# A change to a kernel

A Trainium2 kernel in raw Bass. Each change is traced through the code before it is run; then its result is given, and at the end why.

## The inputs

From the reference program:

~~~python
kernel_name = 'mk_adaln_d1_jaxref_r4_6d898b'
~~~

The reference program's inputs, by name, type and shape:

~~~text
L0_attn_x: float32 [2, 2048, 256]
L0_attn_qkv_w: float32 [768, 256]
L0_attn_qkv_b: float32 [768]
L0_attn_proj_w: float32 [256, 256]
L0_attn_proj_b: float32 [256]
L0_ffn_gate_w: float32 [8, 256]
L0_ffn_gate_b: float32 [8]
L0_ffn_expert_bias: float32 [8]
L0_ffn_w1: float32 [8, 256, 1024]
L0_ffn_b1: float32 [8, 1024]
L0_ffn_w2: float32 [8, 1024, 256]
L0_ffn_b2: float32 [8, 256]
L0_c: float32 [2, 256]
L0_wmod: float32 [256, 1536]
~~~

## The kernel

This version passes the check below. Parts that the changes do not touch are left out, as marked.

~~~python
from contextlib import ExitStack
import numpy as np
import concourse.bass as bass
from concourse import mybir
ALU = mybir.AluOpType
ACT = mybir.ActivationFunctionType
AX = mybir.AxisListType.X
F32 = mybir.dt.float32
F32R = mybir.dt.float32r
I32 = mybir.dt.int32
U32 = mybir.dt.uint32
P = 128
B, N, D = 2, 2048, 256
H, HD = 16, 16
F, E = 1024, 8
T = B * N // P
TB = N // P
KD = D // P
# ... lines 19 to 23 left out
HEADS = 4
UNITS = B * H // HEADS
CH = 512
CHUNKS = N // CH
STEPS = UNITS * CHUNKS
ROWS = 50
DEN = HEADS * N // P
FT = 256
NT = (B * N) // FT + E - 1
# ... lines 33 to 36 left out
def open_sem(ctx, nc, stage):
    return lambda name: ctx.enter_context(nc.semaphore(f"{stage}_{name}"))
def open_mem(ctx, nc, stage):
    sb = lambda name, shape, dt=F32: ctx.enter_context(nc.sbuf_tensor(f"{stage}_{name}", shape, dt))
    ps = lambda name, shape, dt=F32: ctx.enter_context(nc.psum_tensor(f"{stage}_{name}", shape, dt))
    return sb, ps
def front(nc, g):
    LOTS = 4
    ROUND = B * CHUNKS
    STORES = g.qk_stores
    with ExitStack() as ctx:
        sem = open_sem(ctx, nc, "front")
        sb, ps = open_mem(ctx, nc, "front")
# ... lines 50 to 64 left out
        ones = sb("ones", [P, P])
# ... lines 66 to 69 left out
        st = sb("st", [P, TB, 6])
        rT = sb("rT", [TB, P])
# ... lines 72 to 77 left out
        turned = [g.KS[:].rearrange("p a (u t n) -> p a u t n", u=2, t=2)[:, i] for i in range(2)]
# ... lines 79 to 82 left out
        inverse_rows = [psv[0:TB, 0, 0:P], psx[0:TB, 1, 256:256 + P]]
        s_c, s_wa, s_wb, s_wq, s_cols = sem("s_c"), sem("s_wa"), sem("s_wb"), sem("s_wq"), sem("s_cols")
        s_wp = sem("s_wp")
        s_x = [sem(f"s_x{i}") for i in range(LOTS)]
# ... lines 87 to 118 left out
        def _(sp):
            xd = g.x.rearrange("b (t p) d -> p (b t) d", p=P)
            def load_x(i):
                lot = slice(i * T // LOTS, (i + 1) * T // LOTS)
# ... lines 123 to 166 left out
        def _(pool):
            nc.gpsimd.memset(g.ident[:], 0.0).then_inc(set_up, 1)
            pool.wait_ge(set_up, 1)
            nc.gpsimd.affine_select(out=g.ident[:], in_=g.ident[:], compare_op=ALU.not_equal, fill=1.0, base=0,
                                    pattern=[[-1, P]], channel_multiplier=1).then_inc(set_up, 1)
            nc.gpsimd.memset(ones[:], 1.0 / D).then_inc(set_up, 1)
# ... lines 173 to 175 left out
            for n, (at, col) in enumerate(((0, 0), (64, 0), (32, 1), (96, 1))):
                pool.wait_ge(minus_set, n + 1)
                nc.gpsimd.memset(minus[at:at + HD, col:col + 1], -1.0).then_inc(minus_set, 1)
# ... lines 179 to 184 left out
        def _(act):
            act.wait_ge(s_c, 16)
            nc.scalar.activation(cs[:, 0, :], cT[:].rearrange("p k b -> p (k b)"), ACT.Exp, scale=-1.0).then_inc(s_exp, 1)
            def row(b):
                act.wait_ge(squared, b + 1)
                nc.scalar.activation(g.sd[:, 0, b * TB:(b + 1) * TB], g.sd[:, 1, b * TB:(b + 1) * TB], ACT.Sqrt
# ... lines 191 to 245 left out
        def _(dve):
            n_small = [0]
            def then(ins):
                n_small[0] += 1
                ins.then_inc(small, 1)
                dve.wait_ge(small, n_small[0])
# ... lines 252 to 255 left out
            def statistics(b, first, last):
                for t in range(first, last):
                    if t % (T // LOTS) == 0:
                        dve.wait_ge(s_x[(b * TB + t) // (T // LOTS)], 16)
                    ins = nc.vector.bn_stats(st[:, t, :], g.X[:, b * TB + t, :])
                ins.then_inc(stats, 1)
            def aggregate(b):
                dve.wait_ge(stats, 2 * b + 2)
                for t in range(TB):
                    ins = nc.vector.bn_aggr(g.mv[:, b * TB + t, :], st[:, t, :])
                ins.then_inc(aggregated, 1)
                dve.wait_ge(aggregated, b + 1)
                nc.vector.tensor_scalar_add(g.sd[:, 1, b * TB:(b + 1) * TB], g.mv[:, b * TB:(b + 1) * TB, 1], EPS
                                            ).then_inc(squared, 1)
            def invert(b):
                part = slice(b * TB, (b + 1) * TB)
# ... lines 272 to 279 left out
            def spread_scale(b):
                for k in range(KD):
                    last = nc.vector.tensor_scalar_mul(spread[:, k, b, :], ones[:], scale[:, k, b:b + 1])
                last.then_inc(spread_set, 1)
            def make_weights(b, n):
                dve.wait_ge(x_products, n)
                mean = psx[:].rearrange("p a n -> p (a n)")[:, 0:QKV]
                for k in range(KD):
                    last = nc.vector.scalar_tensor_tensor(wf[b][:, k, :], wq[:, k, :], scale[:, k, b:b + 1], mean,
                                                          ALU.mult, ALU.subtract)
# ... lines 290 to 295 left out
            def first_row():
                dve.wait_ge(inverses, 1)
                dve.wait_ge(set_up, 2)
                for t in range(CH // P):
                    last = nc.vector.tensor_scalar(diagonal[:, t, :], g.ident[:], g.rs[:, t:t + 1], float(D),
                                                   ALU.mult, ALU.mult)
# ... lines 302 to 336 left out
            for q in range(ROUND):
# ... lines 338 to 372 left out
                if q == 6:
# ... lines 374 to 378 left out
                    nc.vector.scalar_tensor_tensor(g.K[0][:], g.K[0][:].bitcast(F32), minus[:, 1:2], first_keys,
                                                   ALU.mult, ALU.add)
                    dve.wait_ge(high_queries, 1)
                    nc.vector.scalar_tensor_tensor(g.QM[0][:], g.QM[0][:].bitcast(F32), minus[:, 0:1], g.QS[:],
                                                   ALU.mult, ALU.add)
        @block.tensor
        def _(pe):
# ... lines 386 to 388 left out
            at = 384
            for j in range(2):
                for m in range(KD):
                    for k in range(KD):
                        last = nc.tensor.matmul(psx[:, 1, at:at + B], wmod_a[:, k, j * D + m * P:j * D + (m + 1) * P],
                                                csT[:, k, :], start=k == 0, stop=k == KD - 1)
                    at += B
# ... lines 396 to 409 left out
            def inverse_row(b):
                pe.wait_ge(inverses, b + 1)
                nc.tensor.matmul(inverse_rows[b], g.rs[:, b * TB:(b + 1) * TB], g.ident[:],
# ... lines 413 to 447 left out
            nc.tensor.matmul(psq[:, 1, 1, :], ones[:], diagonal.rearrange("p t n -> p (t n)"), start=True, stop=True
# ... lines 449 to 481 left out
def load_keys(eng, g, stage, unit, done):
    rows = g.qkT[1, bass.ds(unit * 4 * HD, 4 * HD), :].rearrange("(a h e) n -> h e a n", a=2, h=2)
    for hh in range(2):
        for at in (0, HD, 2 * HD):
            eng.dma_start(stage[64 * hh + at:64 * hh + at + HD, :, :], rows[hh]).then_inc(done, 16)
def load_queries(eng, g, unit, c, done):
    rows = g.qkT[0, bass.ds(unit * 4 * HD, 4 * HD), c * CH:(c + 1) * CH].rearrange("(a h e) n -> h e a n", a=2, h=2)
    for hh in range(2):
        for at in (0, HD, 2 * HD):
            eng.dma_start(g.QS[64 * hh + at:64 * hh + at + HD, :, :], rows[hh]).then_inc(done, 16)
# ... lines 492 to 511 left out
def attention(nc, g):
# ... lines 513 to 527 left out
    with ExitStack() as ctx:
        sem = open_sem(ctx, nc, "att")
        sb, ps = open_mem(ctx, nc, "att")
# ... lines 531 to 577 left out
        def pair_tile(s, at):
            return FIRST + (PAIR_TILES + 1) * s + at + 1
        def pair_bank(r, at):
            return (FIRST + (PAIR_TILES + 1) * r + at) % 2
        def pair_number(s, at, shift):
            return PAIR_TILES + 2 * EARLY + PAIR_TILES * s + at - (1 if at > shift else 0) + 1
# ... lines 584 to 601 left out
        def _(sp):
# ... lines 603 to 605 left out
            def fill_rows(s):
                size = g.hs.shape[0] * g.hs.shape[1] // (STEPS * P)
                part = g.hs.rearrange("(n p r) d -> n p (r d)", n=STEPS, p=P)[bass.ds(s, 1)].rearrange("o p x -> (o p) x")
                sp.dma_start(part.rearrange("p (a x) -> p a x", x=512),
                             zero[:].unsqueeze(1).to_broadcast([P, size // 512, 512])).then_inc(filled, 16)
            def load_first_heads():
                sp.wait_ge(g.inverses_out, 16 * 4 * (UNITS // B))
                for c in range(CHUNKS):
                    for dst, src in ((g.KS[:], g.outs_of), (g.scales[0], g.scales_of)):
# ... lines 615 to 637 left out
            load_keys(sp, g, g.KS, 1, keys_in)
# ... lines 639 to 646 left out
            def step(it, r, last):
# ... lines 648 to 655 left out
                if r in (CHUNKS, BODY) and not (last and r == CHUNKS):
                    hold(keys_split, 2 * (2 * it + r // CHUNKS))
                    load_keys(sp, g, g.KS, 2 * it + 1 + r // CHUNKS, keys_in)
# ... lines 659 to 684 left out
        def _(pool):
# ... lines 686 to 700 left out
            nc.gpsimd.memset(g.KS[:], -1.0).then_inc(stage_set, 1)
# ... lines 702 to 729 left out
            def split_keys(unit, i):
# ... lines 731 to 734 left out
                nc.gpsimd.tensor_copy(K[i][:], g.KS[:]).then_inc(high_keys, 1)
                pool.wait_ge(high_keys, unit)
                pool.sem_inc(g.tick_pool)
                low_keys(nc, pool, K[i], g.KS, keys_split, 2 * (unit - 1))
# ... lines 739 to 744 left out
            def step(it, r, last):
# ... lines 746 to 754 left out
                if last and r == CHUNKS + 2:
                    pool.wait_ge(g.first_in, 16 * 2 * CHUNKS)
                    for c in range(CHUNKS):
                        cols = slice(c * CH, (c + 1) * CH)
                        nc.gpsimd.tensor_mul(g.KS[:, :, cols], g.KS[:, :, cols], g.scales[0][:, :, cols]
# ... lines 760 to 767 left out
            for b in range(B):
                gate = g.mod[:, b:b + 1, 0, :]
                nc.gpsimd.tensor_mul(g.wpg[:, b, :, :], wp, gate.to_broadcast([P, KD, D])).then_inc(weights_gated, 1)
            pool.wait_ge(vector_set, B)
            for b in range(B):
                x = g.X[:, b * TB:(b + 1) * TB, :]
                nc.gpsimd.tensor_add(x, x, g.gated[:, b:b + 1, :].to_broadcast([P, TB, D]))
# ... lines 775 to 777 left out
        def _(pe):
# ... lines 779 to 799 left out
            def next_pair(s, r, it, last, at, ahead, n):
                shift = shift_at(r, last)
                number = pair_number(s, at, shift)
                if at == shift + 2:
                    pe.wait_ge(shifts_out, s + 2)
                else:
                    pe.wait_ge(maxima, number - (1 if at == shift + 1 else 2) + AHEAD)
                pair_product(pair_bank(r, at), r + ahead, it, n)
# ... lines 808 to 814 left out
            def value_products(s, r, it, j, half):
                if half == 0:
                    pe.wait_ge(exps, score_tile(s, HEADS * j + HEADS - 1) + HELD)
                if j == 0 and half == 0:
# ... lines 819 to 821 left out
                cols = slice(half * CH // 2, (half + 1) * CH // 2)
                for h in range(HEADS):
                    last = nc.tensor.matmul(PV[32 * h:32 * h + VW, cols], VU[r // CHUNKS % 2][:, j, h, :],
                                            probs[:, j % SLOTS, h, cols], start=j == 0 and half == 0,
                                            stop=j == KT - 1 and half == 1, tile_position=(0, 32 * h))
                if half == 1:
# ... lines 828 to 891 left out
                act.wait_ge(pv_groups, steps_done(s + 1))
                if r >= 2:
                    act.wait_ge(g.stored[r % 2], OUTS * (4 * it + r // 2))
                nc.scalar.copy(g.sums[:, r % 2, :], PV[:]).then_inc(sums_out, 1)
            over_steps(act, step)
        @block.vector
        def _(dve):
            def reduce_pair(number, bank, r, n):
                qt, ab, kc = n // 8, n // 4 % 2, n % 4
                at = HEADS * qt + 2 * ab
                dve.wait_ge(max_products, number)
                nc.vector.reduce_max(mx[:, r % 2, at:at + 2, kc], PM[bank][:], AX).then_inc(maxima, 1)
            def row_maximum(s, r, pairs):
                if not (isinstance(s, int) and s == 0):
                    dve.wait_ge(shifts_ready, s)
                dve.wait_ge(maxima, pairs + AHEAD)
                nc.vector.reduce_max(m16[:], mx[:, r % 2, :, :], AX).then_inc(row_maxima, 1)
            dve.sem_inc(maxima, AHEAD)
            for n in range(PAIR_TILES):
                reduce_pair(n + 1, n % 2, 0, n)
            row_maximum(0, 0, PAIR_TILES)
            for n in range(2 * EARLY):
                reduce_pair(PAIR_TILES + 2 + n, (PAIR_TILES + 1 + n) % 2, 1, n)
            def invert(it, done):
                unit = 2 * it + done - 1
                dve.wait_ge(g.den_in, 16 * (unit + 1))
                dve.wait_ge(g.inverses_out, 16 * 4 * unit)
                dve.sem_inc(g.tick_dve)
                nc.vector.reciprocal(g.inv[:], g.den[:]).then_inc(g.inverted, 1)
            def step(it, r, last):
                s = BODY * it + r
                final = last and r == BODY - 1
                issued = 0
                for j in range(KT):
                    for ab in range(2):
                        ahead = 1 if j < KT - EARLY else 2
                        if ahead == 1 and not final or ahead == 2 and not (last and r >= BODY - 2):
                            n = 2 * (j + EARLY) + ab if ahead == 1 else 2 * (j - KT + EARLY) + ab
                            reduce_pair(pair_tile(s, issued), pair_bank(r, issued), r + ahead, n)
                            issued += 1
                    if j == KT - EARLY - 1 and not final:
                        row_maximum(s + 1, r + 1, PAIR_TILES * (s + 2))
                    if j == SHIFT_GROUP and not final:
                        issued += 1
                    if j == SHIFT_GROUP and r in (CHUNKS, BODY):
                        invert(it, r // CHUNKS)
            over_steps(dve, step)
            gated = [0]
            def then(ins):
                gated[0] += 1
                ins.then_inc(gating, 1)
                dve.wait_ge(gating, gated[0])
            dve.wait_ge(queries_split, 2 * (STEPS - 1))
            for b in range(B):
                mod = g.mod[:, b, :, :]
                nc.vector.tensor_scalar_add(mod[:, 2, :], mod[:, 2, :], 1.0)
                for n, j in enumerate((0, 3)):
                    gate = mod[:, j, :]
                    then(nc.vector.scalar_tensor_tensor(mag[:, n, :], gate, -1.0, gate, ALU.mult, ALU.max))
                    then(nc.vector.tensor_scalar_max(mag[:, n, :], mag[:, n, :], 0.25))
                    then(nc.vector.tensor_scalar(gate, gate, 0.0, 2.0, ALU.is_ge, ALU.mult))
                    last = nc.vector.scalar_tensor_tensor(gate, gate, -1.0, mag[:, n, :], ALU.add, ALU.mult)
                last.then_inc(gates_set, 1)
                dve.wait_ge(gates_set, b + 1)
                nc.vector.tensor_mul(g.gated[:, b, :], g.gated[:, b, :], mod[:, 0, :]).then_inc(vector_set, 1)
def piece(w, c):
    n = w.shape[1] // PIECES
    return w[:, c * n:(c + 1) * n, :]
def tail(nc, g):
    LT = CH // P
    LOTS = B * CHUNKS
    ROUNDS = [(2 * r, 2 * r + 2) for r in range(LOTS // 2 - 1)] + [(LOTS - 2, LOTS - 1), (LOTS - 1, LOTS)]
    RT = 2 * LT
    RING = 4
    KS = B * N // FT
    with ExitStack() as ctx:
        sem = open_sem(ctx, nc, "tail")
        sb, ps = open_mem(ctx, nc, "tail")
        gw = sb("gw", [P, KD, E])
        bias = sb("bias", [P, 3, E])
# ... lines 972 to 978 stand in the diff
        lg = sb("lg", [P, RT, E])
        best = sb("best", [P, RT])
# ... lines 981 to 987 stand in the diff
        distance = sb("distance", [P, E])
        table_of = sb("table_of", [P, T])
        more = sb("more", [P, E, KS])
        tiles = sb("tiles", [P, E])
        end = sb("end", [P, E])
        past = sb("past", [P, 2, NT, E - 1])
        table = sb("table", [P, 2, NT])
        normal = [a[:].rearrange("p a (t d) -> p (a t) d", d=D) for a in (g.QS, g.sums)]
        hT = [sb(f"hT{i}", [P, 2, KD, P]) for i in range(2)]
        psy = [ps(f"psy{i}", [P, 2, D]) for i in range(RING)]
        pst = [ps(f"pst{i}", [P, 2, KD, P]) for i in range(2)]
        psg = ps("psg", [P, CH])
        psr = ps("psr", [P, CH])
        logits_out = psg[:, 0:RT * E].rearrange("p (t e) -> p t e", e=E)
        ranks_all = psr[:, 0:RT * E].rearrange("p (t e) -> p t e", e=E)
        totals_out = psr[:, 256:256 + E]
        s_par, s_set = sem("s_par"), sem("s_set")
        lot_in = [sem(f"lot_in{i}") for i in range(CHUNKS)]
        scaled, products, added, stats = sem("scaled"), sem("products"), sem("added"), sem("stats")
        aggregated, squared, roots, small = sem("aggregated"), sem("squared"), sem("roots"), sem("small")
        scales_ready, normalised, products_by, h_ready = [
            sem(n) for n in "scales_ready normalised products_by h_ready".split()]
        turned, turned_copied, logits, logits_taken = [
            sem(n) for n in "turned turned_copied logits logits_taken".split()]
        hot_set, sofar_set, ranks, slots_set, totals = [
            sem(n) for n in "hot_set sofar_set ranks slots_set totals".split()]
        block = ctx.enter_context(nc.Block())
        def lot(i):
            return slice(i * LT, (i + 1) * LT)
        def of_round(r):
            return slice(LT * ROUNDS[r][0], LT * ROUNDS[r][1])
        def size(r):
# ... lines 1020 to 1025 stand in the diff
        def _(sp):
            sp.dma_start(gw[:], g.gwT.rearrange("(k p) n -> p k n", p=P)).then_inc(s_par, 16)
            sp.dma_start(bias[:, 0, :], g.gate_b.partition_broadcast(P)).then_inc(s_par, 16)
            sp.dma_start(bias[:, 1, :], g.expert_bias.partition_broadcast(P)).then_inc(s_par, 16)
            sp.dma_start(row[:], g.row.partition_broadcast(P)).then_inc(s_par, 16)
            for par in range(2):
                sp.wait_ge(g.stored[par], 16 * (HEADS + 1) * STEPS // 2)
            load_denominators(sp, g, UNITS - 1)
            sp.dma_start(g.w1_first, g.first_weights[0].rearrange("p (k f) -> p k f", k=KD)).then_inc(g.in_w1, 16)
            sp.wait_ge(g.inverted, UNITS)
            store_inverses(sp, g, UNITS - 1)
            sp.wait_ge(g.inverses_out, 16 * 4 * UNITS)
            for c in range(CHUNKS):
                cols = slice(c * CH, (c + 1) * CH)
                sp.wait_ge(products, 2 * (c + 1))
                for dst, src in ((g.KS[:], g.outs_of), (g.scales[1], g.scales_of)):
                    sp.dma_start(dst[:, :, cols], src[D:2 * D, cols].rearrange("(k p) n -> p k n", p=P)
                                 ).then_inc(lot_in[c], 16)
            sp.dma_start(g.w2_first, g.first_weights[1].rearrange("p (k d) -> p k d", k=KF)).then_inc(g.in_w2, 16)
            sp.wait_ge(s_par, 64)
            for c in range(CHUNKS):
                sp.wait_ge(lot_in[c], 32)
# ... lines 1048 to 1058 stand in the diff
                for t in range(LT * ROUNDS[r][0], LT * ROUNDS[r][1]):
                    nc.gpsimd.indirect_dma_start(g.hs, bass.IndirectOffsetOnAxis(g.slot[:, t:t + 1], 0), g.H2[:, t, :],
                                                 None).then_inc(g.scattered, 16)
        @block.scalar
        def _(act):
            def root(i):
                act.wait_ge(squared, i + 1)
                nc.scalar.activation(g.sd[:, 0, lot(i)], g.sd[:, 1, lot(i)], ACT.Sqrt).then_inc(roots, 1)
            def normalise(i):
                act.wait_ge(scales_ready, i + 1)
                if i == 1:
                    for par in range(2):
                        act.wait_ge(g.stored[par], 16 * (HEADS + 1) * STEPS // 2)
                if i >= 2:
                    act.wait_ge(products_by, i - 1)
                for t in range(LT):
                    at = LT * i + t
                    ins = nc.scalar.activation(normal[i % 2][:, t, :], g.X[:, at, :], ACT.Identity,
                                               bias=lift[:, at:at + 1], scale=g.rs[:, at:at + 1])
                ins.then_inc(normalised, 1)
            def copy_turned(n):
                act.wait_ge(turned, n + 1)
                if n >= 2:
                    act.wait_ge(logits, n - 1)
                nc.scalar.copy(hT[n % 2][:], pst[n % 2][:]).then_inc(turned_copied, 1)
            for i in range(LOTS + 1):
                if i < LOTS:
                    root(i)
                    normalise(i)
                if i:
                    for n in (2 * i - 2, 2 * i - 1):
                        copy_turned(n)
                if i == CHUNKS:
                    act.wait_ge(g.in_w1, 16)
                    for c in range(PIECES):
                        nc.scalar.copy(piece(g.w1_part[0], c), piece(g.w1_first, c)).then_inc(g.w1_hi, 1)
                if i == CHUNKS + 2:
                    act.wait_ge(g.in_w2, 16)
                    for c in range(PIECES):
                        nc.scalar.copy(piece(g.w2_part[0], c), piece(g.w2_first, c)).then_inc(g.w2_hi, 1)
        @block.vector
        def _(dve):
            n_small = [0]
            def then(ins):
                n_small[0] += 1
                ins.then_inc(small, 1)
                dve.wait_ge(small, n_small[0])
            def scale_heads(c):
                dve.wait_ge(lot_in[c], 32)
                cols = slice(c * CH, (c + 1) * CH)
                nc.vector.tensor_mul(g.KS[:, :, cols], g.KS[:, :, cols], g.scales[1][:, :, cols]).then_inc(scaled, 1)
            def add(i):
                for n in (2 * i, 2 * i + 1):
                    dve.wait_ge(products, n + 1)
                    x = g.X[:, 2 * n:2 * n + 2, :]
                    nc.vector.tensor_add(x, x, psy[n % RING][:]).then_inc(added, 1)
            def statistics(i):
                if i:
                    dve.wait_ge(aggregated, i)
                for t in range(LT):
                    dve.wait_ge(added, 2 * i + t // 2 + 1)
                    nc.vector.bn_stats(st[:, t, :], g.X[:, LT * i + t, :]).then_inc(stats, 1)
                dve.wait_ge(stats, LT * (i + 1))
                for t in range(LT):
                    ins = nc.vector.bn_aggr(g.mv[:, LT * i + t, :], st[:, t, :])
                ins.then_inc(aggregated, 1)
                dve.wait_ge(aggregated, i + 1)
                nc.vector.tensor_scalar_add(g.sd[:, 1, lot(i)], g.mv[:, lot(i), 1], EPS).then_inc(squared, 1)
            def invert(i):
                sd, v, inv = [g.sd[:, n, lot(i)] for n in range(3)]
                dve.wait_ge(roots, i + 1)
                dve.wait_ge(squared, i + 1)
                then(nc.vector.reciprocal(inv, sd))
                then(nc.vector.tensor_mul(inv, inv, v))
                then(nc.vector.tensor_add(inv, inv, sd))
                then(nc.vector.tensor_scalar_mul(inv, inv, 0.5))
                then(nc.vector.reciprocal(g.rs[:, lot(i)], inv))
                nc.vector.scalar_tensor_tensor(lift[:, lot(i)], g.mv[:, lot(i), 0], -1.0, g.rs[:, lot(i)],
                                               ALU.mult, ALU.mult).then_inc(scales_ready, 1)
            def modulate(i):
                b = i // CHUNKS
                dve.wait_ge(normalised, i + 1)
                over = lambda j: g.mod[:, b, j:j + 1, :].to_broadcast([P, LT, D])
                nc.vector.tensor_mul(g.H2[:, lot(i), :], normal[i % 2], over(2)).then_inc(products_by, 1)
                dve.wait_ge(products_by, i + 1)
                nc.vector.tensor_add(g.H2[:, lot(i), :], g.H2[:, lot(i), :], over(1)).then_inc(h_ready, 1)
            def over_t(a, r):
                return a.unsqueeze(1).to_broadcast([P, size(r), E])
            def choose(r):
                n = size(r)
                top = best[:, 0:n].unsqueeze(2).to_broadcast([P, n, E])
                dve.wait_ge(logits, 2 * ROUNDS[r][1])
                nc.vector.tensor_add(lg[:, 0:n, :], logits_out[:, 0:n, :], over_t(bias[:, 2, :], r)).then_inc(logits_taken, 1)
                dve.wait_ge(logits_taken, r + 1)
                then(nc.vector.reduce_max(best[:, 0:n], lg[:, 0:n, :], AX))
                then(nc.vector.tensor_tensor(eq[:, 0:n, :], lg[:, 0:n, :], top, ALU.is_equal))
                then(nc.vector.tensor_tensor(eq[:, 0:n, :], eq[:, 0:n, :], over_t(rev, r), ALU.mult))
# ... lines 1156 to 1164 stand in the diff
                then(nc.vector.tensor_add(place[:, 0:n, :], ranks_all[:, 0:n, :], over_t(base_row, r)))
                then(nc.vector.tensor_mul(place[:, 0:n, :], place[:, 0:n, :], hot[:, of_round(r), :]))
                then(nc.vector.reduce_sum(slotf[:, of_round(r)], place[:, 0:n, :], AX))
                nc.vector.tensor_copy(g.slot[:, of_round(r)], slotf[:, of_round(r)]).then_inc(slots_set, 1)
            for i in range(LOTS + 3):
                if i < LOTS:
                    add(i)
                    statistics(i)
                if i == 1:
                    dve.wait_ge(s_par, 64)
                    then(nc.vector.tensor_add(bias[:, 2, :], bias[:, 0, :], bias[:, 1, :]))
                for r in ends(i - 3):
                    settle(r)
                for r in ends(i - 2):
                    choose(r)
                if i == 0:
                    dve.wait_ge(g.den_in, 16 * UNITS)
                    dve.wait_ge(g.inverses_out, 16 * 4 * (UNITS - 1))
                    nc.vector.reciprocal(g.inv[:], g.den[:]).then_inc(g.inverted, 1)
                if 1 <= i <= LOTS:
                    modulate(i - 1)
                if i < LOTS:
                    invert(i)
                if CHUNKS - 3 <= i < LOTS - 3:
                    scale_heads(i - CHUNKS + 3)
            dve.wait_ge(totals, 1)
            then(nc.vector.tensor_tensor(more[:], totals_out.unsqueeze(2).to_broadcast([P, E, KS]),
                                         first.unsqueeze(1).to_broadcast([P, E, KS]), ALU.is_gt))
            then(nc.vector.reduce_sum(tiles[:], more[:], AX))
            then(nc.vector.tensor_tensor_scan(end[:], ones[:, 0:E], tiles[:], 0.0, ALU.mult, ALU.add))
            then(nc.vector.tensor_tensor(past[:, 0, :, :], end[:, 0:E - 1].unsqueeze(1).to_broadcast([P, NT, E - 1]),
                                         number.unsqueeze(2).to_broadcast([P, NT, E - 1]), ALU.is_le))
            then(nc.vector.tensor_mul(past[:, 1, :, :], past[:, 0, :, :],
                                      tiles[:, 0:E - 1].unsqueeze(1).to_broadcast([P, NT, E - 1])))
            then(nc.vector.reduce_sum(table[:], past[:], AX))
            nc.vector.tensor_copy(g.which[:], table[:, 0, :])
            then(nc.vector.tensor_sub(table[:, 1, :], number, table[:, 1, :]))
            then(nc.vector.scalar_tensor_tensor(table[:, 1, :], table[:, 0, :], float(KS), table[:, 1, :],
                                                ALU.mult, ALU.add))
            nc.vector.tensor_copy(g.blk[:], table[:, 1, :])
            then(nc.vector.tensor_sub(distance[:], end[:], tiles[:]))
            then(nc.vector.scalar_tensor_tensor(distance[:], distance[:], float(FT), base_row, ALU.mult, ALU.subtract))
            then(nc.vector.tensor_mul(moved[:], hot[:], distance[:].unsqueeze(1).to_broadcast([P, T, E])))
            then(nc.vector.reduce_sum(table_of[:], moved[:], AX))
            then(nc.vector.tensor_add(slotf[:], slotf[:], table_of[:]))
# ... lines 1210 to 1228 stand in the diff
                for t in range(2):
                    for c in range(KD):
                        last = nc.tensor.transpose(pst[n % 2][:, t, c, :], g.H2[:, 2 * n + t, c * P:(c + 1) * P],
                                                   g.ident[:])
                last.then_inc(turned, 1)
            def gate(n):
                pe.wait_ge(turned_copied, n + 1)
                r, first_lot = round_of(n // 2)
                if first_lot and n % 2 == 0:
                    pe.wait_ge(logits_taken, r)
                for t in range(2):
                    at = 2 * n + t - LT * ROUNDS[r][0]
                    for c in range(KD):
                        last = nc.tensor.matmul(logits_out[:, at, :], hT[n % 2][:, t, c, :], gw[:, c, :],
                                                start=c == 0, stop=c == KD - 1)
                last.then_inc(logits, 1)
            def rank(r):
                n = size(r)
                h = hot[:, of_round(r), :]
                ranks_out = ranks_all[:, 0:n, :]
                pe.wait_ge(hot_set, r + 1)
# ... lines 1250 to 1275 stand in the diff
def experts(nc, g):
    SUB = FT // P
    HPAIRS = KF // 2
    with ExitStack() as ctx:
        sem = open_sem(ctx, nc, "ffn")
        sb, ps = open_mem(ctx, nc, "ffn")
        w1 = g.H2[:, 0:KF, :].rearrange("p (k x) d -> p k (x d)", k=KD)
        w2 = g.H2[:, KF:2 * KF, :]
        w1_part = [g.w1_part, [g.K[1][:, i, :].rearrange("p (k x) -> p k x", k=KD) for i in range(2)]]
        w2_part = [g.w2_part, [g.K[0][:, i, :].rearrange("p (f d) -> p f d", f=KF) for i in range(2)]]
        b1 = [sb(f"b1_{i}", [P, KF]) for i in range(2)]
        b2 = [sb(f"b2_{i}", [P, D]) for i in range(2)]
        KS = g.KS[:].rearrange("p a n -> p (a n)")
        hid = KS[:, 0:KF * FT].rearrange("p (f n) -> p f n", f=KF)
        rows = [KS[:, KF * FT + i * SUB * D:KF * FT + (i + 1) * SUB * D].rearrange("p (s d) -> p s d", s=SUB)
                for i in range(2)]
        hid_part = [sb(f"hid_{part}", [P, KF, FT], F32R) for part in ("hi", "lo")]
        hT = [[g.QM[i][:, part, :].rearrange("p (k n) -> p k n", k=KD) for part in range(2)] for i in range(2)]
        y = [g.QS[:, i, :].rearrange("p (s d) -> p s d", s=SUB) for i in range(2)]
        pst = [ps(f"pst{i}", [P, KD, FT]) for i in range(2)]
        psh = [ps(f"psh{i}", [P, 2, FT]) for i in range(4)]
        psy = [ps(f"psy{i}", [P, SUB, D]) for i in range(2)]
        in_w1, in_w2 = g.in_w1, g.in_w2
        in_b1 = [sem(f"in_b1_{i}") for i in range(2)]
        in_b2 = [sem(f"in_b2_{i}") for i in range(2)]
        in_rows = [sem(f"in_rows{i}") for i in range(2)]
        w1_hi, w2_hi = g.w1_hi, g.w2_hi
        w1_lo, w2_lo = sem("w1_lo"), sem("w2_lo")
        turned, hT_hi, hT_lo = sem("turned"), sem("hT_hi"), sem("hT_lo")
        layer1 = sem("layer1")
        hidden = sem("hidden")
        hid_hi, hid_lo = sem("hid_hi"), sem("hid_lo")
        layer2, y_ready = sem("layer2"), sem("y_ready")
        stored = [sem(f"stored{i}") for i in range(2)]
        block = ctx.enter_context(nc.Block())
        def over_tiles(eng, tile):
            rounds = (NT - 4) // 2
            for k in range(2):
                tile(k, k % 2, k // 2)
            with eng.Fori(1, 1 + rounds) as i:
                for par in range(2):
                    tile(2 * i + par, par, i)
            for k in range(2 + 2 * rounds, NT):
                tile(k, k % 2, k // 2)
        def there(k, n):
            return not isinstance(k, int) or 0 <= k + n < NT
        @block.sync
        def _(sp):
            def hold(semaphore, value):
                sp.wait_ge(semaphore, value)
                sp.sem_inc(g.tick_sp)
            def load(k, par, i):
                at = sp.value_load(g.blk[0:1, k:k + 1] if isinstance(k, int) else g.blk[0:1, bass.ds(k, 1)],
                                   min_val=0, max_val=E * (B * N // FT) - 1)
                e = sp.value_load(g.which[0:1, k:k + 1] if isinstance(k, int) else g.which[0:1, bass.ds(k, 1)],
                                  min_val=0, max_val=E - 1)
                def load_rows():
                    hold(turned, k + 1)
                    sp.dma_start(rows[par], g.hs.rearrange("(k s p) d -> k p s d", s=SUB, p=P)[bass.ds(at, 1)]
                                 .rearrange("o p s d -> p (o s) d")).then_inc(in_rows[par], 16)
                if not there(k, -1):
                    hold(g.scattered, 16 * T)
                load_rows()
                if there(k, -1):
                    hold(w1_lo, PIECES * (k + 1))
                    sp.dma_start(w1[:], g.w1[bass.ds(e, 1)].rearrange("o (k p) f -> p (o k) f", p=P)).then_inc(in_w1, 16)
                hold(hidden, KF * (k + 1))
                sp.dma_start(b1[par][:], g.b1T[bass.ds(e, 1)].rearrange("o p k -> p (o k)")).then_inc(in_b1[par], 16)
                if there(k, -1):
                    hold(w2_lo, PIECES * (k + 1))
                    sp.dma_start(w2[:], g.w2[bass.ds(e, 1)].rearrange("o (k p) d -> p (o k) d", p=P)).then_inc(in_w2, 16)
                hold(y_ready, k + 1)
                sp.dma_start(b2[par][:], g.b2[bass.ds(e, 1)].rearrange("o d -> (o d)").partition_broadcast(P)
                             ).then_inc(in_b2[par], 16)
            over_tiles(sp, load)
        @block.gpsimd
        def _(pool):
            def split(k, par, i):
                if not there(k, -1):
                    return
# ... lines 1356 to 1409 left out
        def _(dve):
# ... lines 1411 to 1420 left out
            def add_bias(k, par, n):
# ... lines 1422 to 1424 left out
                nc.vector.tensor_add(y[par], psy[par][:], b2[par][:].unsqueeze(1).to_broadcast([P, SUB, D])
# ... lines 1426 to 1452 left out
        def _(pe):
            PARTS = ((0, 0), (0, 1), (1, 0))
            def turn(k, par, n):
                pe.wait_ge(in_rows[par], 16 * n)
                for s in range(SUB):
                    for c in range(KD):
                        last = nc.tensor.transpose(pst[par][:, c, s * P:(s + 1) * P],
                                                   rows[par][:, s, c * P:(c + 1) * P], g.ident[:])
                last.then_inc(turned, 1)
            pe.sem_inc(turned, AHEAD)
            pe.sem_inc(layer2, 1)
            turn(0, 0, 1)
            def tile(k, par, i):
# ... lines 1466 to 1476 left out
                if there(k, 1):
                    turn(k + 1, 1 - par, i + 1 + par)
# ... lines 1479 to 1481 left out
                for s in range(SUB):
                    for f in range(KF):
                        if s == 0:
                            pe.wait_ge(hid_lo, HPAIRS * (k + 1) + f // 2 + 1)
                        for a, b in PARTS:
                            last = nc.tensor.matmul(psy[par][:, s, :], hid_part[a][:, f, s * P:(s + 1) * P],
# ... lines 1488 to 1491 left out
def combine(nc, g):
    FLIGHT = 8
    with ExitStack() as ctx:
        sem = open_sem(ctx, nc, "comb")
        sb, ps = open_mem(ctx, nc, "comb")
# ... lines 1497 to 1509 left out
        def _(dve):
            for t in range(T):
                b = t // TB
# ... lines 1513 to 1526 left out
def build(nc, ins, consts, out):
# ... lines 1528 to 1537 left out
    g.hs = nc.dram_tensor("routed_rows", (E * B * N, D), F32, kind="Internal").ap()
    g.ys = nc.dram_tensor("expert_rows", (NT * FT, D), F32, kind="Internal").ap()
    g.first_weights = nc.dram_tensor("first_weights", (2, P, KD * F), F32, kind="Internal").ap()
    with ExitStack() as ctx:
        sb, _ = open_mem(ctx, nc, "all")
# ... lines 1543 to 1550 left out
        g.tick_sp, g.tick_pool, g.tick_act, g.tick_dve = [
            ctx.enter_context(nc.semaphore(n)) for n in "tick_sp tick_pool tick_act tick_dve".split()]
        with ExitStack() as inner:
            g.H2 = inner.enter_context(nc.sbuf_tensor("H2", [P, T, D], F32))
            g.V = g.H2[:].rearrange("p t d -> p (t d)").rearrange("p (o t e) -> p o t e", o=B * PAIRS, t=TB)
# ... lines 1556 to 1558 left out
            g.KS = inner.enter_context(nc.sbuf_tensor("KS", [P, 2, N], F32))
# ... lines 1560 to 1565 left out
            g.wpg = isb("wpg", [P, B, KD, D])
# ... lines 1567 to 1590 left out
def routing_row():
    more = FT * np.arange(B * N // FT)
    more[0] = -1
    return np.concatenate([E - np.arange(E), B * N * np.arange(E), more, np.arange(NT)]).astype(np.float32)
def kernel(L0_attn_x, L0_attn_qkv_w, L0_attn_qkv_b, L0_attn_proj_w, L0_attn_proj_b, L0_ffn_gate_w, L0_ffn_gate_b,
# ... lines 1596 to 1600 left out
    laid = {
# ... lines 1602 to 1605 left out
        "b1T": np.asarray(L0_ffn_b1).reshape(E, KF, P).transpose(0, 2, 1), "w2": L0_ffn_w2, "b2": L0_ffn_b2,
# ... lines 1607 to 1621 left out
~~~

## The check

Each version is built for the chip and then run in the instruction-level simulator with its race detector on. The run must end, and the outputs must be finite and agree with the reference within bounds. A version can fail by a data race, a semaphore race, a deadlock, NaN or inf, wrong values, a read of memory that it has not written, or a refusal by the build. The simulator fills memory that was never written with NaN and refuses most reads of bytes that still belong to an earlier tile.

## Change 1, to the kernel above

~~~diff
--- before.py
+++ after.py
@@ -972,7 +972,7 @@
         row = sb("row", [P, g.row.shape[-1]])
         rev, base_row, first, number = [row[:, a:b] for a, b in (
             (0, E), (E, 2 * E), (2 * E, 2 * E + KS), (2 * E + KS, 2 * E + KS + NT))]
-        below = sb("below", [P, P])
+        from_here = sb("from_here", [P, P])
         ones = sb("ones", [P, P])
         st = sb("st", [P, LT, 6])
         lift = sb("lift", [P, T])
@@ -981,7 +981,9 @@
         eq = sb("eq", [P, RT, E])
         hot = sb("hot", [P, T, E])
         sofar = sb("sofar", [P, len(ROUNDS) + 1, E])
-        inside = sb("inside", [P, E])
+        hot_now = sb("hot_now", [P, E * RT])
+        upto = sb("upto", [P, E * RT])
+        going_on = [sb(f"going_on{n}", [P, E * LT * (n + 1)]) for n in range(2)]
         place = sb("place", [P, RT, E])
         slotf = sb("slotf", [P, T])
         moved = sb("moved", [P, T, E])
@@ -1020,6 +1022,8 @@
             return LT * (ROUNDS[r][1] - ROUNDS[r][0])
         def round_of(i):
             return [(r, i == a) for r, (a, b) in enumerate(ROUNDS) if a <= i < b][0]
+        def counted(r):
+            return upto[:, 0:E * size(r)].rearrange("p (e t) -> p e t", e=E)
         def ends(i):
             return [r for r, (a, b) in enumerate(ROUNDS) if b == i + 1]
         @block.sync
@@ -1048,11 +1052,16 @@
         @block.gpsimd
         def _(pool):
             nc.gpsimd.memset(ones[:], 1.0).then_inc(s_set, 1)
-            nc.gpsimd.memset(below[:], 1.0).then_inc(s_set, 1)
+            nc.gpsimd.memset(from_here[:], -1.0).then_inc(s_set, 1)
             nc.gpsimd.memset(sofar[:, 0, :], 0.0).then_inc(sofar_set, 1)
-            pool.wait_ge(s_set, 2)
-            nc.gpsimd.affine_select(out=below[:], in_=below[:], compare_op=ALU.is_ge, fill=0.0, base=-1,
-                                    pattern=[[1, P]], channel_multiplier=-1).then_inc(s_set, 1)
+            for n in range(2):
+                nc.gpsimd.memset(going_on[n][:], 1.0).then_inc(s_set, 1)
+            pool.wait_ge(s_set, 4)
+            nc.gpsimd.affine_select(out=from_here[:], in_=from_here[:], compare_op=ALU.is_ge, fill=0.0, base=0,
+                                    pattern=[[-1, P]], channel_multiplier=1).then_inc(s_set, 1)
+            for n in range(2):
+                starts = going_on[n][:].rearrange("p (e t) -> p e t", e=E)[:, :, 0:1]
+                nc.gpsimd.memset(starts, 0.0).then_inc(s_set, 1)
             for r in range(len(ROUNDS)):
                 pool.wait_ge(h_ready, ROUNDS[r][1])
                 pool.wait_ge(slots_set, r + 1)
@@ -1156,9 +1165,15 @@
                 then(nc.vector.reduce_max(best[:, 0:n], eq[:, 0:n, :], AX))
                 nc.vector.tensor_tensor(hot[:, of_round(r), :], over_t(rev, r), top, ALU.is_equal).then_inc(hot_set, 1)
                 dve.wait_ge(hot_set, r + 1)
-                then(nc.vector.reduce_sum(inside[:], hot[:, of_round(r), :].rearrange("p t e -> p e t"), AX))
+                by_expert = hot[:, of_round(r), :].rearrange("p t e -> p e t")
+                then(nc.vector.tensor_copy(hot_now[:, 0:E * n].rearrange("p (e t) -> p e t", e=E), by_expert))
+                if r:
+                    dve.wait_ge(ranks, r)
+                dve.wait_ge(s_set, 7)
+                then(nc.vector.tensor_tensor_scan(upto[:, 0:E * n], going_on[n // LT - 1][:], hot_now[:, 0:E * n], 0.0,
+                                                  ALU.mult, ALU.add))
                 dve.wait_ge(sofar_set, r + 1)
-                nc.vector.tensor_add(sofar[:, r + 1, :], sofar[:, r, :], inside[:]).then_inc(sofar_set, 1)
+                nc.vector.tensor_add(sofar[:, r + 1, :], sofar[:, r, :], counted(r)[:, :, n - 1]).then_inc(sofar_set, 1)
             def settle(r):
                 n = size(r)
                 dve.wait_ge(ranks, r + 1)
@@ -1210,19 +1225,18 @@
             nc.vector.tensor_copy(g.result[:], slotf[:]).then_inc(small, 1)
         @block.tensor
         def _(pe):
-            def project(i):
-                b, c = i // CHUNKS, i % CHUNKS
+            def project(i, half):
+                b, c, n = i // CHUNKS, i % CHUNKS, 2 * i + half
                 if b:
                     pe.wait_ge(scaled, c + 1)
-                for n in (2 * i, 2 * i + 1):
-                    if n >= RING:
-                        pe.wait_ge(added, n - RING + 1)
-                    for t in range(2):
-                        at = (2 * n + t) % TB
-                        for k in range(KD):
-                            last = nc.tensor.matmul(psy[n % RING][:, t, :], g.KS[:, k, at * P:(at + 1) * P],
-                                                    g.wpg[:, b, k, :], start=k == 0, stop=k == KD - 1)
-                    last.then_inc(products, 1)
+                if n >= RING:
+                    pe.wait_ge(added, n - RING + 1)
+                for t in range(2):
+                    at = (2 * n + t) % TB
+                    for k in range(KD):
+                        last = nc.tensor.matmul(psy[n % RING][:, t, :], g.KS[:, k, at * P:(at + 1) * P],
+                                                g.wpg[:, b, k, :], start=k == 0, stop=k == KD - 1)
+                last.then_inc(products, 1)
             def turn(n):
                 if n >= 2:
                     pe.wait_ge(turned_copied, n - 1)
@@ -1250,26 +1264,29 @@
                 pe.wait_ge(sofar_set, r + 1)
                 if r:
                     pe.wait_ge(slots_set, r)
-                nc.tensor.matmul(ranks_out, below[:], h, start=True, stop=False)
-                for lag in range(1, n):
-                    nc.tensor.matmul(ranks_out[:, lag:, :], ones[:], h[:, 0:n - lag, :], start=False, stop=False)
+                nc.tensor.matmul(ranks_out, from_here[:], h, start=True, stop=False)
+                nc.tensor.matmul(ranks_out, ones[:], counted(r).rearrange("p e t -> p t e"), start=False, stop=False)
                 nc.tensor.matmul(ranks_out, ones[:], sofar[:, r:r + 1, :].to_broadcast([P, n, E]),
                                  start=False, stop=True).then_inc(ranks, 1)
-            project(0)
-            project(1)
+            for i in range(2):
+                for half in range(2):
+                    project(i, half)
             pe.wait_ge(s_par, 64)
-            pe.wait_ge(s_set, 3)
+            pe.wait_ge(s_set, 5)
             for i in range(LOTS + 1):
+                if i + 2 < LOTS:
+                    project(i + 2, 0)
+                if i < LOTS:
+                    pe.wait_ge(h_ready, i + 1)
+                    turn(2 * i)
+                    turn(2 * i + 1)
+                if i + 2 < LOTS:
+                    project(i + 2, 1)
                 for r in ends(i - 1):
                     rank(r)
                 if i < LOTS:
-                    pe.wait_ge(h_ready, i + 1)
-                    for n in (2 * i, 2 * i + 1):
-                        turn(n)
-                    for n in (2 * i, 2 * i + 1):
-                        gate(n)
-                if i + 2 < LOTS:
-                    project(i + 2)
+                    gate(2 * i)
+                    gate(2 * i + 1)
             pe.wait_ge(sofar_set, len(ROUNDS) + 1)
             pe.wait_ge(slots_set, len(ROUNDS))
             nc.tensor.matmul(totals_out, ones[:], sofar[:, len(ROUNDS), :], start=True, stop=True).then_inc(totals, 1)
~~~

### Trace

1. Hunks in order.
   - Declarations: `below` becomes `from_here` [P,P]. `inside` (32 B) goes. `hot_now` and `upto` (64 floats each) and `going_on0`/`going_on1` (32 and 64 floats) come in.
   - `counted(r)`: a view of `upto[:, 0:E*size(r)]` as (e, t).
   - Pool: `from_here` is filled with -1 and selected. `going_on` is set to 1, and its starts to 0. `s_set` now reaches 7.
   - `choose`: `hot` is copied to `hot_now` and scanned into `upto`. New waits on `ranks` and `s_set`. `sofar` is now fed from `counted(r)[:, :, n-1]`.
   - `project` takes a half.
   - `rank`: the lag loop is replaced by one matmul over `counted(r)`. The PE loop is reordered, and its `s_set` wait becomes 5.

2. Sizes. LT=4, RT=8, LOTS=8. ROUNDS = (0,2),(2,4),(4,6),(6,7),(7,8), so `size` is 8,8,8,4,4. `going_on[n // LT - 1]` is index 1 (64 wide) for n=8 and index 0 (32 wide) for n=4, matching `upto[:, 0:E * n]`. Growth is 256+256+128+256-32 = 864 bytes per partition; no total can be formed, and the growth is small.

3. Arithmetic of `rank`. The old select kept m-p-1>=0, so row m summed p<m. The new one keeps p-m>=0 at -1, giving minus the sum over p>=m of tile t. The scan runs state = going_on*state + hot_now, the operand order also used for `end`, and the zero at each expert's start resets it, so `upto` is an inclusive count over t. Ones times `upto` gives all earlier tiles plus the whole of tile t; subtracting p>=m leaves earlier tiles plus p<m. This equals the old rank. `counted(r)[:, :, n-1]` equals the old `inside`. The values are right when the bytes are current.

4. Does `s_set` reach its thresholds in order? `ones` gives 1, `from_here` 2, `going_on` 3 and 4; then `pool.wait_ge(s_set, 4)`, the select gives 5, and the two start memsets 6 and 7. PE's 5 covers `from_here` and `ones`. DVE's 7 covers both `going_on` tiles. The start memsets rewrite bytes whose filler is covered by the wait for 4. Could a start memset meet PE's 5 instead of the select? All come from the Pool queue, which the Trainium skill describes as strict FIFO per Q7 core, and an instruction completes only once all eight cores are done. A core finishes its select share before its start-memset share, so the select's increment precedes theirs. Closed.

5. Can the new `dve.wait_ge(ranks, r)` block for ever? DVE settles `ends(i-3)` and chooses `ends(i-2)`: choose 0..4 at i=3,5,7,8,9, settle 0..4 at i=4,6,8,9,10. Before choose(1) at i=5, settle(0) has waited for ranks 1. Before choose(2), settle(1) has waited for 2. At i=8 settle(2) waits for 3 just before choose(3), and at i=9 settle(3) waits for 4 before choose(4). The new wait is already met each time. It also protects `upto` against overwriting while rank(r-1) reads it.

6. Does the PE reorder cycle? At PE i=2, `h_ready` 3 comes from modulate(2) in DVE i=3, which needs add(3), and project(3, both halves) was issued at PE i=1. Its choose(0) needs logits 4, from the gates of PE i=0,1. DVE i=4 needs products 10: project(4,0) stands before the `h_ready` wait and project(4,1) after the turns, both reachable once DVE i=3 ends. Settle(0) at DVE i=4 needs rank(0), issued at PE i=2. For the PSUM ring, n=2i+4+half needs `added` 2i+1+half, from add(i). gate(2i) needs `turned_copied`, from ACT iteration i+1, which needs DVE i+1's invert; DVE i+1's choose needs only gates through PE i-1. `scaled` c+1 is given at DVE i=c+1 and needed at PE i=c+2. At the end, rank(4) at PE i=8 needs `hot_set` 5 from DVE i=9, which needs logits 16 from PE i=7. No cycle.

7. Who orders the scan's write of `upto` before `rank` reads it? `rank(r)` waits `pe.wait_ge(hot_set, r + 1)`, `pe.wait_ge(sofar_set, r + 1)`, and for r>0 `pe.wait_ge(slots_set, r)`. `hot_set` r+1 is raised by the `is_equal`, before the copy and the scan. `sofar_set` starts with the memset's 1, so choose(r)'s add raises it to r+2; the value r+1 belongs to choose(r-1). `slots_set` r belongs to settle(r-1). The scan itself raises only `small`, which the printed `rank` never waits on. None of rank's own waits covers the scan.

8. Does another PE wait cover it? The new loop puts `pe.wait_ge(h_ready, i + 1)` before `rank`. On DVE, choose precedes `modulate(i - 1)` in one iteration, and `then` blocks until the scan is complete.
   - rank(0), PE i=2: h_ready 3 is modulate(2), DVE i=3, after choose(0). Covered.
   - rank(1), i=4: h_ready 5, DVE i=5, after choose(1). Covered.
   - rank(2), i=6: h_ready 7, DVE i=7, after choose(2). Covered.
   - rank(3), i=7: h_ready 8, DVE i=8, after choose(3). Covered.
   - rank(4), i=8: `if i < LOTS` is false, so there is no h_ready wait, no turn, no gate and no project.

9. The last trip. At PE i=8, rank(4) waits hot_set 5, sofar_set 5 (sofar[4], from choose(3)) and slots_set 4 (settle(3), earlier in DVE i=9). The last to arrive is hot_set 5. From there DVE still has the copy to `hot_now`, a completion wait, and the scan into `upto[:, 0:32]`. Meanwhile PE issues the `from_here` matmul and then the one reading `counted(4)`, the same 32 columns. DVE's wait for ranks 4 concerns rank(3) only. Write and read are unordered on every schedule; in time PE would probably read round 3's counts, which are finite and stale.

10. Remaining access: the `sofar` add reads `upto` after the scan's own completion wait, and the next scan comes after a wait for that add's `sofar_set`. Closed.

11. Weighing: the arithmetic, sizes and slot counts hold, and rounds 0 to 3 are ordered only through `h_ready`. Round 4 lacks that wait, so an unordered SBUF write and read of `upto` should be reported as a data race ahead of any comparison of the wrong ranks.

Verdict before the run: it fails with a data race (chance of passing: 4 in 100).

### Result

The version failed with a data race.

~~~text
RaceCondition: Single-core race (core 0)
WRITE(tail_upto) without proper synchronization with prior op READ(tail_upto) which is PE instruction #8697, but this WRITE is only synchronized with PE instructions through #8695.
Prior Instruction I-16633 :  PE Matmult out=[dt.float32@tail_psr_set:[[512, 128], [1, 32]]] in=[dt.float32@tail_upto_set:[[64, 128], [1, 4], [4, 8]], dt.float32@tail_ones_set:[[128, 128], [1, 128]]] start_tensor_calc=False stop_tensor_calc=False tile_size=(128, 128) tile_position=(0, 0) 
Current Instruction I-16305 : DVE TensorScalarPtr wait:S[tail_s_set]>=7 out=[dt.float32@tail_upto_set:[[64, 128], [1, 32]]] in=[dt.float32@tail_going_on0_set:[[32, 128], [1, 32]], 0, dt.float32@tail_hot_now_set:[[64, 128], [1, 32]]] op0=AluOpType.mult reverse0=False op1=AluOpType.add reverse1=False apply_transpose=False is_tensor_scalar_addr=False is_scalar_tensor_tensor=True is_tensor_tensor_scan=True negate_second_output=False  update:S[tail_small]++1
~~~

## Trying a fix

Steps 7 and 9 found it: READ #8697 is `rank(4)`'s matmul over `counted(4)`, and the WRITE I-16305 is `choose(4)`'s scan into the same 32 columns of `tail_upto`. A repair must make `rank` wait for `sofar_set` r+2, raised by `choose(r)`'s add after the scan.

~~~diff
--- before.py
+++ after.py
@@ -1262,5 +1262,5 @@
                 ranks_out = ranks_all[:, 0:n, :]
                 pe.wait_ge(hot_set, r + 1)
-                pe.wait_ge(sofar_set, r + 1)
+                pe.wait_ge(sofar_set, r + 2)
                 if r:
                     pe.wait_ge(slots_set, r)
~~~

The add of `choose(r)` is issued after `then` has waited for the scan, so value r+2 orders the scan before every matmul of `rank(r)`. No cycle follows: `choose(r)` needs only `ranks` r and gates issued earlier. Later adds wait for `ranks` r+1. That wait also orders the next scan after the add's read of `upto`, which step 10 leaned on. A fault in left-out lines or in values remains the risk. Chance of passing: 92 in 100.

The patched version passed the check.

The run confirms that waiting for r+2 clears the race and completes; the patched version was not run on a chip. It cures the fault. Given up: in round 4 the `from_here` matmul, which needs no `upto`, also waits for the scan and the add; in rounds 0 to 3 the wait for `h_ready` already held it behind both. Two words were too strong: "must", since a semaphore on the scan would also do, and "needs only", since `choose` also has `dve.wait_ge(s_set, 7)` and `dve.wait_ge(sofar_set, r + 1)`, which Pool's set-up and the adds of earlier rounds meet.

## Why change 1 failed

The deciding rule: with no barrier between them, a consumer on another engine must come after a wait for a count raised once the producer is complete. Before the change `rank(r)` read only constants, `hot` and `sofar[:, r]`, which `hot_set` r+1 and `sofar_set` r+1 protected. A chip could be harmed too: the Trainium skill's page "Trainium Architecture — The Big Picture" says that engines synchronise only through semaphores, so stale counts could be used and give wrong slots. That is not run.

The trace in hindsight. The forecast was right. Steps 7 to 9 decided it, and the message, with its read placed before the write, fits step 9's stale read.

Step 10 is false: "the next scan comes after a wait for that add's `sofar_set`". In `choose(r)` the line `dve.wait_ge(sofar_set, r + 1)` stands after the scan. Before it come the waits on later DVE instructions through `then`, on the same in-order queue. In the patched version `ranks` r also implies that add, because `rank(r-1)` has waited for `sofar_set` r+1. The message does not concern that pair.

To carry over. When an instruction starts to read a buffer that another engine writes in the same round, check each wait's count against the instruction that raises it. Test the last trip too, where a loop's conditional wait is skipped.
